# A change to a kernel

A Trainium2 kernel in raw Bass. Each change is traced through the code before it is run; then its result is given, and at the end why.

## The inputs

The reference program's inputs, by name, type and shape:

~~~text
L0_attn_x: float32 [4, 2048, 256]
L0_attn_sin: float32 [1369, 16]
L0_attn_cos: float32 [1369, 16]
L0_attn_w_qkv: float32 [256, 768]
L0_attn_b_qkv: float32 [768]
L0_attn_w_proj: float32 [256, 256]
L0_attn_b_proj: float32 [256]
L0_ffn_w_gate: float32 [704, 256]
L0_ffn_w_up: float32 [704, 256]
L0_ffn_w_down: float32 [256, 704]
~~~

## The kernel

This version passes the check below. Parts that the changes do not touch are left out, as marked.

~~~python
from contextlib import ExitStack
import concourse.bass as bass
from concourse import mybir
F32 = mybir.dt.float32
BF16 = mybir.dt.bfloat16
F32R = mybir.dt.float32r
I32 = mybir.dt.int32
ALU = mybir.AluOpType
ACT = mybir.ActivationFunctionType
AX = mybir.AxisListType
P = 128
B, N, C = 4, 2048, 256
H, DH = 16, 16
HALF = DH // 2
G = B * H
# ... lines 16 to 18 left out
FH = FF // 2
BLK = 16
CT = C // P
CHUNK = 512
CHUNKS = N // CHUNK
NCH = B * CHUNKS
KT = N // P
TILES = B * KT
SCALE = 0.25
EPS = 1e-5
PARTS = 2
STACK = 3 * DH
MROWS = 3
ROWS = MROWS + STACK
SROW = 64
# ... lines 34 to 40 left out
STEADY = 1.25 * 2.0 ** 22
TILES_S = KT * CHUNKS
PAIRS = TILES_S // 2
S_BANKS, T_BANKS, O_BANK = 4, 3, 7
# ... lines 45 to 50 left out
JOBS = X_JOBS + B * CT * CHUNKS
JOB_BUFS = 3
JOB_AT = list(range(X_JOBS)) + [H * (b + 1) + 4 + j for b in range(B - 1) for j in range(CT * CHUNKS)]
FIRST_LATE = len(JOB_AT)
LATE_FROM = 6
LATE_STORE = 10
LONG = 5
# ... lines 58 to 63 stand in the diff
    def __init__(self, eng, i):
        self.eng, self.i, self.products = eng, i, {}
    def __mul__(self, k):
        if k not in self.products:
            self.products[k] = self.eng.snap(self.i * k)
        return self.products[k]
class At:
    def __init__(self, i, c):
        self.i, self.c, self.u = i, c, c % UNROLL
    def times(self, k, plus=0):
        return self.i * (UNROLL * k) + (self.c * k + plus)
    def back(self, steps):
        return At(self.i, self.c - steps)
    def static(self, c):
        return isinstance(self.i, int) and self.c == c
    def quad(self, k, plus=0):
        return self.i * k + (self.c // UNROLL * k + plus)
def wait_after(eng, sem, value):
# ... lines 82 to 90 stand in the diff
def m_place(g):
    return 0 if g == 0 else 1 + (g - 1) * (TILES_S + 1) + M_AFTER + 1
# ... lines 93 to 99 stand in the diff
    if n.u != 3:
        return None
    if alone:
        return (n.back(-8), slice(4, 8)) if isinstance(n.i, int) and n.c >= TILES - 8 else None
    return n, slice(0, 8 if n.c >= 8 else 4)
def each_head(fn):
    for g in range(G):
        fn(At(0, g))
def layer_kernel(nc, x, xT, sinT, cosT, w_qk, w_v, b_qk, b_v, w_proj, b_proj, w_gate, w_up, w_down, eye, out):
    nc.disable_value_cache = True
    ctx = ExitStack()
    with ctx:
        def sb(name, shape, dt=F32):
            return ctx.enter_context(nc.sbuf_tensor(name, shape, dt))
        def sem(name):
            return ctx.enter_context(nc.semaphore(name))
# ... lines 116 to 119 left out
        att_dram = nc.dram_tensor("att", (G, DH + 1, N), F32, kind="Internal").ap()
        xb_dram = nc.dram_tensor("x_and_bias", (B * N, C), F32, kind="Internal").ap()
        scaled_dram = nc.dram_tensor("att_scaled", (B, CT, P, N), F32, kind="Internal").ap()
        inv_dram = nc.dram_tensor("inverse_sums", (G, N), F32, kind="Internal").ap()
        ps = ctx.enter_context(nc.psum_tensor("ps", [P, 8, 512], F32))
        ident = sb("ident", [P, P])
        ident16 = sb("ident16", [P, P], BF16)
        v_all = sb("v_all", [P, B * H * KT * DH])
        wgT = sb("wgT", [P, CT, FF])
        wuT = sb("wuT", [P, CT, FF])
        wdT = sb("wdT", [P, 6, C])
        wp = sb("wp", [P, CT, C])
# ... lines 132 to 183 left out
        at_r = [take(CT * P, "p (c t) -> p c t", c=CT) for _ in range(4)]
        jobs = [take(2 * CHUNK) for _ in range(JOB_BUFS)]
        xr_r = [take(C) for _ in range(4)]
        y_r = [take(C) for _ in range(LONG)]
        x1_r = [take(C) for _ in range(LONG)]
        xh_r = [take(C) for _ in range(4)]
        xm_r, xs_r = ([take(C) for _ in range(2)] for _ in range(2))
        xhT_r = [take(C, "p (c t) -> p c t", c=CT) for _ in range(2)]
# ... lines 192 to 195 left out
        std, rstd, shift, ln_t, ln_d, sums, var, power, steady = (take(8) for _ in range(9))
# ... lines 197 to 213 left out
        c_in = [sem(f"c_in{i}") for i in range(4)]
# ... lines 215 to 220 left out
        wt_psum, wt_out, b_const, bias_psum, bias_done = (sem(n) for n in (
# ... lines 222 to 225 left out
        s_psum, s_done, neg_max, m_step, m_split = (sem(n) for n in ("s_psum", "s_done", "neg_max", "m_step", "m_split"))
        mt_psum, mt_out, t_psum, p_ready = (sem(n) for n in ("mt_psum", "mt_out", "t_psum", "p_ready"))
        pv_step, v_staged, o_out, inverted = (sem(n) for n in ("pv_step", "v_staged", "o_out", "inverted"))
        proj_psum, y_done, y_step = (sem(n) for n in ("proj_psum", "y_done", "y_step"))
        var_step, root_done, ln_step, x1_done = (sem(n) for n in ("var_step", "root_done", "ln_step", "x1_done"))
        q_max, q_small, x_scaled, h_scaled, x_power, h_power, xq_step = (sem(n) for n in (
            "q_max", "q_small", "x_scaled", "h_scaled", "x_power", "h_power", "xq_step"))
        x_steady, h_steady = (sem(n) for n in ("x_steady", "h_steady"))
        xr_step, xh_done, xhT_psum, xhT_out = (sem(n) for n in ("xr_step", "xh_done", "xhT_psum", "xhT_out"))
        gu_psum, e_done, h_done = (sem(n) for n in ("gu_psum", "e_done", "h_done"))
        hq_step, hr_step, hq_done, hT_psum, hT_out, dn_psum = (sem(n) for n in (
            "hq_step", "hr_step", "hq_done", "hT_psum", "hT_out", "dn_psum"))
        y2_done, y2_step, o_done = (sem(n) for n in ("y2_done", "y2_step", "o_done"))
# ... lines 239 to 246 left out
        def _(sp):
# ... lines 248 to 265 left out
            sp.dma_start(ident[:, :], eye).then_inc(ident_in, 16)
            load_rows(wu_n, w_up, wffn_in[1])
            sp.dma_start(wd_n, w_down.rearrange("(r p) f -> p r f", p=P)).then_inc(wffn_in[2], 16)
            sp.dma_start(wp[:, :, :], w_proj.rearrange("(c p) n -> p c n", p=P)).then_inc(wp_in, 16)
# ... lines 270 to 296 left out
            def split_first(n):
                if n.c == FIRST_SPLIT:
                    wait_stores(sp, CHUNKS)
# ... lines 300 to 311 left out
            def load_maxima(g):
                sp.wait_ge(mt_out, g + 1)
                for j in range(MROWS):
                    sp.dma_start(qst[g % 2][j:j + 1, :].bitcast(F32),
                                 m_rows[g % 2][j * KT:(j + 1) * KT, :]).then_inc(m_in[g % 2], 16)
                    if g >= G - 2:
                        sp.dma_start(qst[g % 2][SROW + STACK + j:SROW + STACK + j + 1, :].bitcast(F32),
                                     m_rows[g % 2][j * KT:(j + 1) * KT, :]).then_inc(m_in[g % 2], 16)
            sp.wait_ge(b_const, 1)
# ... lines 321 to 329 left out
            def load_job(j):
# ... lines 331 to 339 left out
                b, ct, tokens = job_place(j)
# ... lines 341 to 347 left out
            def store_job(j):
# ... lines 349 to 353 left out
                else:
                    b, ct, tokens = job_place(j)
                    sp.dma_start(scaled_dram[b, ct, :, tokens], buf[:, 0:CHUNK]).then_inc(stored, 16)
            def head(bm, c):
                g = bm * 8 + c if isinstance(bm, int) else G // 2
                g1, g2, g3, bm_t, bm_s = (k if isinstance(bm, int) else sp.snap(k) for k in (
                    bm * 8 + (c - 1), bm * 8 + (c - 2), bm * 8 + (c - 3), bm + (c + 1) // 8, bm + (c + 2) // 8))
                if bm < G // 8 - 1:
                    if c == 0:
                        load_whole(bm + 1, 0)
                    if c == 2:
                        store_split(bm + 1, 0)
                    if c == 3:
                        load_whole(bm + 1, 1)
                    if c == 5:
                        store_split(bm + 1, 1)
                    if c == 6:
                        sp.wait_ge(split_out, 16 * PARTS * 2 * (bm + 2))
                if g < G - 1:
                    if g >= 1:
                        sp.wait_ge(t_psum, bm * (8 * TILES_S) + c * TILES_S)
                    load_t(bm_t, (c + 1) % 8)
                if g < G - 2:
                    sp.wait_ge(s_psum, bm * (8 * PAIRS) + (c + 1) * PAIRS)
                    load_s(bm_s, (c + 2) % 8)
                if 1 <= g <= G:
                    sp.wait_ge(o_out, bm * 8 + c)
                    for qb in range(CHUNKS):
                        sp.dma_start(att_dram[g1, :, qb * CHUNK:(qb + 1) * CHUNK],
                                     ost[(c - 1) % 2][32 * qb:32 * qb + DH + 1, :]).then_inc(o_store[(c - 1) % 2], 16)
                if 2 <= g <= G + 1:
                    if g >= 6:
                        sp.wait_ge(inv_out[(c - 2) % 4], bm * 32 + 16 * ((c - 6) // 4 + 1))
                    sp.wait_ge(o_store[c % 2], bm * (64 * CHUNKS) + 16 * CHUNKS * ((c - 2) // 2 + 2))
                    sp.dma_start(sum_t[(c - 2) % 4], att_dram[g2, DH, :].rearrange("(p t) -> p t", p=P)
                                 ).then_inc(sum_in[(c - 2) % 4], 16)
                if g >= 3:
                    sp.wait_ge(inverted, bm * 8 + (c - 2))
                    sp.dma_start(inv_dram[g3].rearrange("(p t) -> p t", p=P), sum_t[(c - 3) % 4]
                                 ).then_inc(inv_out[(c - 3) % 4], 16)
                if g - 2 in JOB_AT:
                    store_job(JOB_AT.index(g - 2))
                if g in JOB_AT:
                    load_job(JOB_AT.index(g))
                if g < G - 1:
                    load_maxima(g + 1)
            for c in range(8):
                head(0, c)
# ... lines 402 to 408 stand in the diff
                if n >= 4:
                    sp.wait_ge(y_done, n - 3)
                tokens = slice(n % KT * P, n % KT * P + P)
                sp.dma_start(at_r[c], scaled_dram[b].rearrange("c p t -> p c t")[:, :, tokens]).then_inc(c_in[c], 16)
                sp.dma_start(xr_r[c], xb_dram[n * P:(n + 1) * P, :]).then_inc(c_in[c], 16)
            def jobs_stored(count):
                for p in range(JOB_BUFS):
                    sp.wait_ge(job_out[p], 16 * ((count - p + JOB_BUFS - 1) // JOB_BUFS))
# ... lines 417 to 429 stand in the diff
                    if late + 2 < JOBS:
                        load_job(late + 2)
                if n == (B - 1) * KT:
                    jobs_stored(JOBS)
                load_tile(n)
        @block.tensor
        def _(pe):
            def transpose_weights(w):
                pe.wait_ge(ident_in, 16)
                pe.wait_ge(w_quant, 2 * w + 2)
                if w < 2:
                    groups = [(ct, r) for ct in range(CT) for r in ((0, 4), (4, 6))]
                else:
                    groups = [(hf, r) for hf in range(2) for r in range(CT)]
                for k, (a, r) in enumerate(groups):
                    n = 4 * w + k
                    wait_after(pe, wt_out, n - 1)
                    if w < 2:
                        for j in range(*r):
                            rows = min(P, FF - j * P)
                            mm = nc.tensor.transpose(ps[:, 6 + n % 2, (j - r[0]) * P:(j - r[0]) * P + rows],
                                                     (wg_n, wu_n)[w][0:rows, j, a * P:a * P + P], ident[0:rows, 0:rows])
                    else:
                        for j, (f0, nf) in enumerate(FK):
                            mm = nc.tensor.transpose(ps[0:nf, 6 + n % 2, j * P:j * P + P],
                                                     wd_n[:, r, a * FH + f0:a * FH + f0 + nf], ident[:, :])
                    mm.then_inc(wt_psum, 1)
            def weights(n):
# ... lines 458 to 460 left out
                if n.static(W_STEPS[2]):
# ... lines 462 to 464 left out
                    for c in range(CT):
                        mm = nc.tensor.matmul(ps[:, 6, 0:C], bv_cols[:, c], wp[:, c], start=(c == 0), stop=(c == CT - 1))
                    mm.then_inc(bias_psum, 1)
            pe.wait_ge(wa_in, 48)
            def project(n):
                p = n.u % 2
                pe.wait_ge(xt_in[p], n.quad(32, 16 * (n.u // 2 + 1)))
                for m in range(4):
                    wait_after(pe, qk_out, n.times(4, m - 3))
                    for c in range(CT):
                        mm = nc.tensor.matmul(ps[:, m, :], wqk[:, c, m * P:(m + 1) * P], xt[p][:, c],
                                              start=(c == 0), stop=(c == CT - 1))
                    mm.then_inc(qk_psum, 1)
                for v in range(2):
                    wait_after(pe, v_out, n.times(2, v - 1))
                    for t in range(2):
                        for c in range(CT):
                            mm = nc.tensor.matmul(ps[:, 4 + v, t * C:(t + 1) * C],
                                                  xt[p][:, c, (2 * v + t) * P:(2 * v + t + 1) * P], wv[:, c],
                                                  start=(c == 0), stop=(c == CT - 1))
                    mm.then_inc(v_psum, 1)
# ... lines 486 to 488 left out
            def s_tile(g, i):
                pair = i // 2
                if i == 0:
                    pe.wait_ge(s_in[g.u % 2], g.quad(128, 64 * (g.u // 2 + 1)))
                if i % 2 == 0 and not (g.static(0) and pair < 2):
                    pe.wait_ge(s_done, g.times(PAIRS, pair - 1))
                qt, kc = i // CHUNKS, i % CHUNKS
                q, k = qst[g.u % 2], kst[g.u % 2]
                mm = nc.tensor.matmul(ps[:, i % S_BANKS, :], q[SROW:SROW + STACK, qt * P:(qt + 1) * P],
                                      k[SROW:SROW + STACK, kc * CHUNK:(kc + 1) * CHUNK], start=True, stop=True)
                if i % 2:
                    mm.then_inc(s_psum, 1)
            def t_bank_free(place):
                back = place - T_BANKS
                if back == m_place(G):
# ... lines 504 to 506 left out
                g, i = divmod(back - 1, TILES_S + 1)
                if back == 0 or i == M_AFTER + 1:
                    pe.wait_ge(mt_out, 1 if back == 0 else g + 2)
                else:
                    pe.wait_ge(p_ready, g * TILES_S + i - (i > M_AFTER) + 1)
            def m_tile(g):
                pe.wait_ge(m_split, g + 1)
                t_bank_free(m_place(g))
                nc.tensor.transpose(ps[0:MROWS * KT, t_bank(m_place(g)), 0:P // 2].bitcast(BF16),
                                    mp[g % 2].rearrange("p j q -> p (j q)"), ident16[:, :]).then_inc(mt_psum, 1)
            def t_tile(g, kb, qb):
                i = kb * CHUNKS + qb
                if i == 0:
                    pe.wait_ge(t_in[g.u % 2], g.quad(128, 64 * (g.u // 2 + 1)))
# ... lines 521 to 530 stand in the diff
                    pe.wait_ge(ones_in, 32)
                nc.tensor.matmul(ps[:, bank_of_t(g.c, i), :], kst[g.u % 2][first:first + ROWS, kb * P:(kb + 1) * P],
                                 qst[g.u % 2][first:first + ROWS, qb * CHUNK:(qb + 1) * CHUNK],
                                 start=True, stop=True).then_inc(t_psum, 1)
            def pv(g, kb, half):
                if kb == 0 and half == 0:
                    pe.wait_ge(v_staged, g.times(1, 1))
                    wait_after(pe, o_out, g.times(1))
                if half == 0:
                    pe.wait_ge(p_ready, g.times(TILES_S, CHUNKS * (kb + 1)))
                first = half * CHUNK // 2
                for qb in range(CHUNKS):
                    mm = nc.tensor.matmul(ps[32 * qb:32 * qb + 32, O_BANK, first:first + CHUNK // 2], vs[g.u % 2][:, kb, :],
                                          pt[kb % 2][:, qb * CHUNK + first:qb * CHUNK + first + CHUNK // 2],
# ... lines 545 to 550 stand in the diff
                    for qb in range(CHUNKS):
                        i = kb * CHUNKS + qb + AHEAD
                        if i < TILES_S and not g.static(G - 1):
                            s_tile(nxt, i)
                        elif i >= TILES_S and not g.static(G - 1) and not g.static(G - 2):
                            s_tile(after, i - TILES_S)
                        t_tile(g, kb, qb)
                        if kb * CHUNKS + qb == M_AFTER and not g.static(G - 1):
                            m_tile(g.c + 1)
                        halves = [HALF_AFTER.index(qb)] if qb in HALF_AFTER else []
                        if g.static(G - 1):
                            halves = [0, 1] if qb == CHUNKS - 1 else []
                        for half in halves:
                            if kb:
# ... lines 565 to 570 stand in the diff
                s_tile(At(0, 1), i)
                if i == 7:
                    m_tile(0)
            pe.wait_ge(b_const, 2)
            pe.wait_ge(v_out, 2 * NCH)
            pe.wait_ge(bias_done, 1)
# ... lines 577 to 598 stand in the diff
                if not (isinstance(n.i, int) and n.c + 2 >= TILES):
                    pe.wait_ge(xhT_out, n.times(1, 3))
                for bank, tiles in ((1, LESS), (6, FULL)):
                    for j, k in enumerate(tiles):
                        f0, nf = k // 3 * FH + FK[k % 3][0], FK[k % 3][1]
                        mm = nc.tensor.transpose(ps[0:nf, bank, j * P:(j + 1) * P], hh_r[n.u][:, f0:f0 + nf], ident[:, :])
                    mm.then_inc(hT_psum, 1)
            def gate_up(n):
                pe.wait_ge(xhT_out, n.times(1, 1))
                for hf in range(2):
                    wait_after(pe, h_done, n.times(2, hf - 1))
                    for ct in range(CT):
                        for w, bank in ((wgT, 2 + 2 * hf), (wuT, 3 + 2 * hf)):
                            mm = nc.tensor.matmul(ps[:, bank, 0:FH], xhT_r[n.u % 2][:, ct], w[:, ct, hf * FH:(hf + 1) * FH],
# ... lines 613 to 618 stand in the diff
                        pe.wait_ge(hT_out, n.times(2, 1 + (j > 0)))
                    nf = FK[k % 3][1]
# ... lines 621 to 627 stand in the diff
                for w in range(3):
                    if not step.static(W_STEPS[w]):
                        continue
                    for k in range(4):
                        n = 4 * w + k
                        act.wait_ge(wt_psum, n + 1)
                        if w < 2:
                            ct, (c0, c1) = k // 2, ((0, 4 * P), (4 * P, FF))[k % 2]
                            nc.scalar.activation((wgT, wuT)[w][:, ct, c0:c1], ps[:, 6 + n % 2, 0:c1 - c0], ACT.Copy
                                                 ).then_inc(wt_out, 1)
                        else:
                            hf, r, nf = k // 2, k % 2, FK[2][1]
                            nc.scalar.activation(wdT[:, 3 * hf:3 * hf + 2, r * P:(r + 1) * P],
                                                 ps[:, 6 + n % 2, 0:2 * P].rearrange("p (j t) -> p j t", j=2), ACT.Copy)
                            nc.scalar.activation(wdT[0:nf, 3 * hf + 2, r * P:(r + 1) * P], ps[0:nf, 6 + n % 2, 2 * P:3 * P],
                                                 ACT.Copy).then_inc(wt_out, 1)
            act.wait_ge(prep, 3)
            act.wait_ge(wa_in, 48)
            def v_out_of_psum(n):
                for v in range(2):
                    k0 = n.u * 4 + 2 * v
                    dst = v_all[:, bass.ds(n.quad(H * KT * DH), H * KT * DH)].rearrange("p (h t d) -> p t h d", h=H, t=KT)
                    nc.scalar.activation(dst[:, k0:k0 + 2], ps[:, 4 + v, :].rearrange("p (t h d) -> p t h d", t=2, h=H),
                                         ACT.Copy).then_inc(v_out, 1)
            def qk_out_of_psum(n):
# ... lines 653 to 655 left out
                for m in range(4):
                    act.wait_ge(qk_psum, n.times(4, m + 1))
                    nc.scalar.activation(qx[n.c % 3][:, m], ps[:, m, :], ACT.Identity, bias=bqk[:, m:m + 1],
                                         scale=1.0 if m % 2 else SCALE).then_inc(qk_out, 1)
                    if m == 0 and not n.static(0):
# ... lines 661 to 663 left out
                for a, b in ((0, 64), (64, 0)):
                    nc.scalar.activation(rot[p][a:a + 64], qx[n.c % 3][b:b + 64], ACT.Copy).then_inc(rot_ready, 1)
            run_straight(NCH, [(0, qk_out_of_psum), (2, weights_out)])
            act.wait_ge(v_psum, 2 * NCH)
            v_out_of_psum(At(0, NCH - 1))
            act.sem_inc(o_store[0], 16 * CHUNKS)
            act.sem_inc(o_store[1], 16 * CHUNKS)
            def maxima(g):
                act.wait_ge(mt_psum, g + 1)
                if g >= 2:
                    act.wait_ge(m_in[g % 2], 16 * MROWS * (g // 2))
                nc.scalar.activation(m_rows[g % 2], ps[0:MROWS * KT, t_bank(m_place(g)), 0:P // 2].bitcast(BF16), ACT.Copy
                                     ).then_inc(mt_out, 1)
            def out_of_psum(g):
# ... lines 678 to 683 stand in the diff
                    for qb in range(CHUNKS):
                        i = kb * CHUNKS + qb
                        act.wait_ge(t_psum, g.times(TILES_S, i + 1))
                        nc.scalar.activation(pt[kb % 2][:, qb * CHUNK:(qb + 1) * CHUNK],
                                             ps[:, bank_of_t(g.c, i), :], ACT.Exp).then_inc(p_ready, 1)
                        if not g.static(0) and i == O_AFTER:
# ... lines 690 to 704 stand in the diff
                nc.scalar.activation(o_r[n.u], y2_r[n.c % LONG], ACT.Identity, bias=shift[:, 4 + n.u:5 + n.u],
                                     scale=rstd[:, 4 + n.u:5 + n.u]).then_inc(o_done, 1)
# ... lines 707 to 723 stand in the diff
                act.wait_ge(hT_psum, n.times(2, 1))
                nc.scalar.activation(hT_r[n.u % 2][0:nf, 0:2], ps[0:nf, 1, 0:2 * P].rearrange("p (k t) -> p k t", k=2),
                                     ACT.Copy).then_inc(hT_out, 1)
                act.wait_ge(hT_psum, n.times(2, 2))
                nc.scalar.activation(hT_r[n.u % 2][:, 2:6], ps[:, 6, :].rearrange("p (k t) -> p k t", k=4), ACT.Copy
                                     ).then_inc(hT_out, 1)
            def silu(n):
                wait_after(act, h_done, n.times(2, -2))
                for hf in range(2):
                    act.wait_ge(gu_psum, n.times(2, hf + 1))
# ... lines 734 to 741 stand in the diff
        def _(dve):
            def quantise(jobs):
                def v(a):
                    return a.rearrange("p (b e) -> p b e", e=BLK)
                def bc(a, blocks):
                    return a.unsqueeze(2).broadcast_to([P, blocks, BLK])
                for k in range(1, 9):
                    for x, xn, m, am, sc, inv, step, at, blocks in jobs:
# ... lines 750 to 753 left out
                        elif k == 2:
                            ins = nc.vector.tensor_scalar(inv, am, BELOW / 6.0, 1e-12 * BELOW, ALU.mult, ALU.max)
                        elif k == 3:
                            ins = nc.vector.tensor_scalar(sc, am, 1.0 / 6.0, 1e-12, ALU.mult, ALU.max)
                        elif k == 4:
                            ins = nc.vector.reciprocal(inv, inv)
                        elif k == 5:
                            ins = nc.vector.tensor_tensor(v(xn), v(x), bc(inv, blocks), ALU.mult)
                        elif k == 6:
                            ins = nc.vector.tensor_scalar(m.bitcast(I32), xn.bitcast(I32), EXPONENT, None, ALU.bitwise_and)
                        elif k == 7:
# ... lines 765 to 783 left out
            nc.vector.tensor_copy(ident16[:, :], ident[:, :]).then_inc(prep, 1)
            dve.wait_ge(wp_in, 48)
            nc.vector.tensor_copy(bv_cols[:, :, :], bv_t.unsqueeze(2).broadcast_to([P, CT, P])).then_inc(prep, 1)
# ... lines 787 to 797 left out
            def later_weights(n):
                for w in (1, 2):
                    if n.static(W_STEPS[w]):
                        quantise_weights(w)
            run_straight(NCH, [(1, rope), (0, times_cos), (0, later_weights)])
            dve.wait_ge(bias_psum, 1)
            nc.vector.tensor_tensor(bp_bc[:, :], ps[:, 6, 0:C], bp_bc[:, :], ALU.add).then_inc(bias_done, 1)
            def maxima(g):
                for i in range(PAIRS):
                    bank = 2 * i % S_BANKS
                    dve.wait_ge(s_psum, g.times(PAIRS, i + 1))
                    nc.vector.tensor_reduce(mx[g.u % 2][:, i // 2, i % 2:i % 2 + 1],
                                            ps[:, bank:bank + 2, :].rearrange("p b t -> p (b t)"), AX.X, ALU.max
                                            ).then_inc(s_done, 1)
                    if i == PAIRS - 1:
                        dve.wait_ge(s_done, g.times(PAIRS, i + 1))
                        nc.vector.tensor_reduce(nm[g.u % 2], mx[g.u % 2], AX.X, ALU.max, negate=True).then_inc(neg_max, 1)
                    if i == 23 and g.c >= 4:
                        invert_sums(g.back(4))
            def invert_sums(g):
# ... lines 818 to 827 stand in the diff
                    return
                e, cols = group
                at = lambda k: e.quad(VAR_STEPS, k)
                g_bn, g_var, g_sums, g_d = bn[:, cols], var[:, cols], sums[:, cols], ln_d[:, cols]
                if cols.start == 0:
                    dve.wait_ge(y_step, e.times(1, 1))
                if cols.stop == 8:
                    dve.wait_ge(y2_step, e.back(8).times(1, 1))
                nc.vector.tensor_tensor(g_d, g_bn[:, :, 1], g_bn[:, :, 4], ALU.subtract).then_inc(var_step, 1)
                nc.vector.tensor_tensor(g_var, g_bn[:, :, 2], g_bn[:, :, 5], ALU.add).then_inc(var_step, 1)
                nc.vector.tensor_tensor(g_sums, g_bn[:, :, 1], g_bn[:, :, 4], ALU.add).then_inc(var_step, 1)
                dve.wait_ge(var_step, at(1))
                nc.vector.tensor_tensor(g_d, g_d, g_d, ALU.mult).then_inc(var_step, 1)
                dve.wait_ge(var_step, at(2))
                nc.vector.tensor_scalar(g_var, g_var, 1.0 / C, EPS, ALU.mult, ALU.add).then_inc(var_step, 1)
                dve.wait_ge(var_step, at(5))
                nc.vector.scalar_tensor_tensor(out=g_var, in0=g_d, scalar=0.25, in1=g_var,
                                               op0=ALU.mult, op1=ALU.add).then_inc(var_step, 1)
            def inverse_std(n, alone):
                group = norm_group(n, alone)
                if not group:
                    return
                e, cols = group
                sd, t, r = std[:, cols], ln_t[:, cols], rstd[:, cols]
                def link(k, ins):
                    ins.then_inc(ln_step, 1)
                    dve.wait_ge(ln_step, e.quad(LN_STEPS, k))
                dve.wait_ge(root_done, e.quad(1, 1))
                if cols.start == 0:
                    wait_after(dve, x1_done, e.times(1, -3))
                if cols.stop == 8:
                    wait_after(dve, o_done, e.back(8).times(1, -3))
                link(1, nc.vector.tensor_tensor(t, sd, sd, ALU.mult))
                link(2, nc.vector.tensor_tensor(t, t, var[:, cols], ALU.mult))
                link(3, nc.vector.tensor_scalar(t, t, -0.5, 1.5, ALU.mult, ALU.add))
                link(4, nc.vector.tensor_tensor(r, sd, t, ALU.mult))
                nc.vector.scalar_tensor_tensor(out=shift[:, cols], in0=sums[:, cols], scalar=-0.5, in1=r,
                                               op0=ALU.mult, op1=ALU.mult).then_inc(ln_step, 1)
            def residual1(n):
                dve.wait_ge(proj_psum, n.times(1, 1))
                wait_after(dve, x1_done, n.times(1, 1 - LONG))
                nc.vector.tensor_tensor(y_r[n.c % LONG], ps[:, 0, 0:C], xr_r[n.u], ALU.add).then_inc(y_done, 1)
                dve.wait_ge(y_done, n.times(1, 1))
                nc.vector.bn_stats(bn[:, n.u], y_r[n.c % LONG]).then_inc(y_step, 1)
            def residual2(n):
                dve.wait_ge(dn_psum, n.times(1, 1))
                wait_after(dve, o_done, n.times(1, 1 - LONG))
                nc.vector.tensor_tensor(y2_r[n.c % LONG], ps[:, 7, 0:C], x1_r[n.c % LONG], ALU.add).then_inc(y2_done, 1)
                dve.wait_ge(y2_done, n.times(1, 1))
                nc.vector.bn_stats(bn[:, 4 + n.u], y2_r[n.c % LONG]).then_inc(y2_step, 1)
# ... lines 878 to 889 left out
            def largest_x(n):
                dve.wait_ge(x1_done, n.times(1, 1))
                wait_after(dve, xhT_psum, n.times(1, -3))
                wait_after(dve, xh_done, n.times(1, -1))
# ... lines 894 to 906 left out
            def powers_x(n):
                dve.wait_ge(x_scaled, n.times(1, 1))
                nc.vector.tensor_scalar(xm_r[n.u % 2].bitcast(I32), xh_r[n.u].bitcast(I32), POWER_BITS, TO_LARGE,
                                        ALU.bitwise_and, ALU.bitwise_xor).then_inc(x_power, 1)
# ... lines 911 to 914 left out
            def round_x(n):
                dve.wait_ge(x_power, n.times(1, 1))
# ... lines 917 to 922 left out
            def quantise_xh(n):
                p, h = n.u % 2, n.back(2)
                largest_x(n)
                if n.c < 2:
                    dve.wait_ge(q_max, n.c + 1)
                    scales(p, XB, n)
                    scale_x(n)
                    powers_x(n)
                    round_x(n)
                    return
                largest_h(h)
                dve.wait_ge(q_max, n.times(2, 0))
                scales(p, slice(0, HB.stop), n)
                scale_x(n)
                scale_h(h)
                powers_x(n)
                round_x(n)
                powers_h(h)
                round_h(h)
            def quantise_last_h(n):
                if n.static(TILES - 2) or n.static(TILES - 1):
                    largest_h(n)
                    dve.wait_ge(q_max, n.c + TILES + 1)
# ... lines 946 to 949 left out
            def silu_up(n):
                wait_after(dve, hT_psum, n.times(2, -6))
                for hf in range(2):
                    cols = slice(hf * FH, (hf + 1) * FH)
# ... lines 954 to 962 stand in the diff
            nc.gpsimd.memset(wu_n[LEFT:P, 5, :], 0.0).then_inc(w_pad, 1)
            def round_weights(w):
                pool.wait_ge(w_step, 8 * w + 8)
                v, sc = w_nat[w].rearrange("p (b e) -> p b e", e=BLK), w_sc[w].unsqueeze(2)
# ... lines 967 to 987 left out
            def later_weights(n):
                for w in (1, 2):
                    if n.static(W_STEPS[w]):
                        round_weights(w)
            run_straight(NCH, [(0, times_sin), (0, split_first), (0, later_weights)])
            wait_stores(pool, NCH)
            for s in range(2):
                mm = nc.gpsimd.memset(kst[s][0:MROWS, :].bitcast(F32), 1.0)
            mm.then_inc(b_const, 1)
            pool.wait_ge(b_const, 1)
            nc.gpsimd.memset(ones[:, :], 1.0)
            for p in range(2):
                nc.gpsimd.memset(vs[p][:, :, DH + 1:], 0.0)
                mm = nc.gpsimd.memset(vs[p][:, :, DH:DH + 1], 1.0)
# ... lines 1002 to 1007 stand in the diff
            def job(j):
                buf = jobs[j % JOB_BUFS]
                pool.wait_ge(job_in[j % JOB_BUFS], 32 * (j // JOB_BUFS + 1))
# ... lines 1011 to 1017 left out
            def split_maxima(g):
# ... lines 1019 to 1028 left out
                if g.c % 8 in SPLIT_AT and g.c // 8 < G // 8 - 1:
                    for piece in range(PIECES):
                        split(2 * (g.c // 8 + 1) + SPLIT_AT.index(g.c % 8), piece)
                if g.c - 2 in JOB_AT:
# ... lines 1033 to 1039 stand in the diff
                    job(j)
            def rounded(t, steady, sc, step, at, done, blocks):
                v = t.rearrange("p (b e) -> p b e", e=BLK)
                nc.gpsimd.tensor_tensor(t, t, steady, ALU.subtract).then_inc(step, 1)
                pool.wait_ge(step, at)
                nc.gpsimd.tensor_tensor(v, v, sc.unsqueeze(2).broadcast_to([P, blocks, BLK]), ALU.mult).then_inc(done, 1)
            def round_x(n):
                pool.wait_ge(xq_step, n.times(1, 1))
                pool.wait_ge(x_steady, n.times(1, 1))
                rounded(xh_r[n.u], xs_r[n.u % 2], q_sc[n.u % 2][:, XB], xr_step, n.times(1, 1), xh_done, C // BLK)
            def round_h(n):
                p, nb = n.u % 2, FH // BLK
                pool.wait_ge(hq_step, n.times(1, 1))
                pool.wait_ge(h_steady, n.times(1, 1))
                for hf in range(2):
# ... lines 1055 to 1063 stand in the diff
                    pool.wait_ge(var_step, e.quad(VAR_STEPS, VAR_STEPS))
                    wait_after(pool, ln_step, e.quad(LN_STEPS))
                    nc.gpsimd.tensor_tensor(std[:, cols], var[:, cols], power[:, cols], ALU.pow).then_inc(root_done, 1)
            run_straight(TILES, [(6, round_x), (2, lambda n: inverse_root(n, False)), (10, lambda n: inverse_root(n, True)),
                                 (8, round_h), (8, late_job)])
def kernel(**inputs):
# ... lines 1070 to 1077 left out
    arrays = {
# ... lines 1079 to 1085 left out
        "b_v": b[2 * C:].reshape(CT, P).T,
# ... lines 1087 to 1101 left out
~~~

## The check

Each version is built for the chip and then run in the instruction-level simulator with its race detector on. The run must end, and the outputs must be finite and agree with the reference within bounds. A version can fail by a data race, a semaphore race, a deadlock, NaN or inf, wrong values, a read of memory that it has not written, or a refusal by the build. The simulator fills memory that was never written with NaN and refuses most reads of bytes that still belong to an earlier tile. The race detector takes semaphore waits and drains, with what follows from them, as order. Queue order serves between TensorE's matmuls and transposes, except in the row-tile case below; on another engine it does not order a compute instruction's write after an earlier compute instruction's read, whatever the distance. It also counts as data races, when nothing orders them, two engines on one PSUM bank and 32-partition quadrant, reads included; two matmuls from different row tiles of one tiling mode into one bank and quadrant; and two Pool instructions in which different Q7 cores both read or both write the same 16 partitions, the cores being counted from each operand's start partition. A wait on an engine's compute instruction covers its earlier compute instructions. Most reads of SBUF or PSUM bytes last written under another tensor's name are refused, padding included.

## Change 1, to the kernel above

~~~diff
--- before.py
+++ after.py
@@ -58,6 +58,12 @@
 PIECES = 2
 FIRST_SPLIT = 5
 SPLIT_AT = (2, 5)
+PROJ_AT = (8, 12, 16, 20, 28, 34)
+TURN_AT = 51
+NORM_AT = (36, 39)
+STEADY_AT = (43, 49)
+TURNED_AT = 56
+LAST_BANKS, LAST_FROM = 5, 2
 VAR_STEPS = 6
 LN_STEPS = 5
 class Turn:
@@ -82,9 +88,9 @@
     if not isinstance(value, int) or value > 0:
         eng.wait_ge(sem, value)
 def run_straight(total, stages):
-    for s in range(total + max(lag for lag, _ in stages)):
-        for lag, fn in stages:
-            if 0 <= s - lag < total:
+    for s in range(total + max(stage[0] for stage in stages)):
+        for lag, fn, *begun in stages:
+            if sum(begun) <= s - lag < total:
                 fn(At(0, s - lag))
 def t_place(g, i):
     return 1 + g * (TILES_S + 1) + i + (i > M_AFTER)
@@ -93,7 +99,7 @@
 def t_bank(place):
     return S_BANKS + place % T_BANKS
 def bank_of_t(g, i):
-    return i % O_BANK if g == G - 1 else t_bank(t_place(g, i))
+    return LAST_FROM + i % LAST_BANKS if g == G - 1 else t_bank(t_place(g, i))
 def alone(g, i):
     return g * TILES_S + i + AHEAD >= (G - 1) * TILES_S
 def norm_group(n, alone):
@@ -402,7 +408,7 @@
             for bm in range(1, G // 8 - 1):
                 for c in range(8):
                     head(bm, c)
-            for c in range(8):
+            for c in range(7):
                 head(G // 8 - 1, c)
             def load_tile(n):
                 b, c = n // KT, n % 4
@@ -417,13 +423,17 @@
             jobs_stored(FIRST_LATE)
             for n in range(4):
                 load_tile(n)
+            head(G // 8 - 1, 7)
+            for n in range(4, 9):
+                load_tile(n)
             for c in range(3):
                 head(G // 8, c)
+                load_tile(9 + c)
             for p in range(2):
                 sp.wait_ge(o_store[p], 16 * CHUNKS * (G // 2 + 1))
             for j in range(FIRST_LATE, FIRST_LATE + 2):
                 load_job(j)
-            for n in range(4, TILES):
+            for n in range(12, TILES):
                 late = (n - LATE_FROM - LATE_STORE) // 2 + FIRST_LATE
                 if n % 2 == 0 and FIRST_LATE <= late < JOBS:
                     store_job(late)
@@ -521,10 +531,10 @@
                     pe.wait_ge(m_in[g.c % 2], 16 * MROWS * (g.c // 2 + 1) + (16 * MROWS if g.c >= G - 2 else 0))
                 if g.c < G - 1:
                     t_bank_free(t_place(g.c, i))
-                elif i < S_BANKS:
+                elif i < S_BANKS - LAST_FROM:
                     pe.wait_ge(s_done, G * PAIRS)
                 else:
-                    pe.wait_ge(p_ready, g.c * TILES_S + max(0, i - O_BANK + 1))
+                    pe.wait_ge(p_ready, g.c * TILES_S + max(0, i - LAST_BANKS + 1))
                 first = 0
                 if i % 2 and alone(g.c, i):
                     first = SROW
@@ -545,6 +555,20 @@
                                           start=(kb == 0 and half == 0), stop=(kb == KT - 1 and half == 1))
                 if half:
                     mm.then_inc(pv_step, 1)
+            def proj(n):
+                pe.wait_ge(c_in[n.u], n.quad(32, 32))
+                wait_after(pe, y_done, n.times(1))
+                for ct in range(CT):
+                    mm = nc.tensor.matmul(ps[:, 0, 0:C], at_r[n.u][:, ct], wp[:, ct], start=(ct == 0), stop=(ct == CT - 1))
+                mm.then_inc(proj_psum, 1)
+            def xT_tile(n):
+                pe.wait_ge(xh_done, n.times(1, 1))
+                wait_after(pe, xhT_out, n.times(1))
+                wait_after(pe, hT_out, n.times(2, -4))
+                for ct in range(CT):
+                    mm = nc.tensor.transpose(ps[:, 1, C + ct * P:C + (ct + 1) * P],
+                                             xh_r[n.u][:, ct * P:(ct + 1) * P], ident[:, :])
+                mm.then_inc(xhT_psum, 1)
             def head(g):
                 nxt, after = g.back(-1), g.back(-2)
                 for kb in range(KT):
@@ -565,6 +589,12 @@
                                 pv(g, kb - 1, half)
                             elif not g.static(0):
                                 pv(g.back(1), KT - 1, half)
+                        if g.static(G - 1):
+                            i = kb * CHUNKS + qb
+                            if i in PROJ_AT:
+                                proj(At(0, PROJ_AT.index(i)))
+                            if i == TURN_AT:
+                                xT_tile(At(0, 0))
             for i in range(TILES_S):
                 s_tile(At(0, 0), i)
             for i in range(AHEAD):
@@ -577,22 +607,6 @@
             each_head(head)
             for half in range(2):
                 pv(At(0, G - 1), KT - 1, half)
-            pe.wait_ge(o_out, G)
-            pe.wait_ge(s_done, G * PAIRS)
-            def proj(n):
-                pe.wait_ge(c_in[n.u], n.quad(32, 32))
-                wait_after(pe, y_done, n.times(1))
-                for ct in range(CT):
-                    mm = nc.tensor.matmul(ps[:, 0, 0:C], at_r[n.u][:, ct], wp[:, ct], start=(ct == 0), stop=(ct == CT - 1))
-                mm.then_inc(proj_psum, 1)
-            def xT_tile(n):
-                pe.wait_ge(xh_done, n.times(1, 1))
-                wait_after(pe, xhT_out, n.times(1))
-                wait_after(pe, hT_out, n.times(2, -4))
-                for ct in range(CT):
-                    mm = nc.tensor.transpose(ps[:, 1, C + ct * P:C + (ct + 1) * P],
-                                             xh_r[n.u][:, ct * P:(ct + 1) * P], ident[:, :])
-                mm.then_inc(xhT_psum, 1)
             def hT_tile(n):
                 pe.wait_ge(hq_done, n.times(2, 2))
                 wait_after(pe, hT_out, n.times(2))
@@ -613,6 +627,8 @@
                                                   start=(ct == 0), stop=(ct == CT - 1))
                     mm.then_inc(gu_psum, 1)
             def down(n):
+                if n.static(0):
+                    pe.wait_ge(o_out, G)
                 wait_after(pe, y2_done, n.times(1))
                 for j, k in enumerate(LESS + FULL):
                     if j in (0, len(LESS)):
@@ -621,7 +637,7 @@
                     mm = nc.tensor.matmul(ps[:, 7, 0:C], hT_r[n.u % 2][0:nf, j], wdT[0:nf, k],
                                           start=(j == 0), stop=(j == 5))
                 mm.then_inc(dn_psum, 1)
-            run_straight(TILES, [(7, xT_tile), (1, proj), (7, gate_up), (9, hT_tile), (9, down)])
+            run_straight(TILES, [(7, xT_tile, 1), (1, proj, len(PROJ_AT)), (7, gate_up), (9, hT_tile), (9, down)])
         @block.scalar
         def _(act):
             def weights_out(step):
@@ -678,6 +694,19 @@
                 act.wait_ge(pv_step, g.times(KT, KT))
                 act.wait_ge(o_store[g.u % 2], g.quad(32 * CHUNKS, 16 * CHUNKS * (g.u // 2 + 1)))
                 nc.scalar.activation(ost[g.u % 2], ps[:, O_BANK, :], ACT.Copy).then_inc(o_out, 1)
+            def norm1(n):
+                act.wait_ge(ln_step, n.quad(LN_STEPS, LN_STEPS))
+                wait_after(act, y2_done, n.times(1, 1 - LONG))
+                nc.scalar.activation(x1_r[n.c % LONG], y_r[n.c % LONG], ACT.Identity, bias=shift[:, n.u:n.u + 1],
+                                     scale=rstd[:, n.u:n.u + 1]).then_inc(x1_done, 1)
+            def steady_x(n):
+                act.wait_ge(x_power, n.times(1, 1))
+                nc.scalar.activation(xs_r[n.u % 2], xm_r[n.u % 2], ACT.Identity, bias=steady[:, 0:1]).then_inc(x_steady, 1)
+            def xT_out(n):
+                act.wait_ge(xhT_psum, n.times(1, 1))
+                wait_after(act, gu_psum, n.times(2, -2))
+                nc.scalar.activation(xhT_r[n.u % 2], ps[:, 1, C:2 * C].rearrange("p (c t) -> p c t", c=CT),
+                                     ACT.Copy).then_inc(xhT_out, 1)
             def head(g):
                 for kb in range(KT):
                     wait_after(act, pv_step, g.times(KT, kb - 1))
@@ -690,15 +719,17 @@
                             out_of_psum(g.back(1))
                         if i == M_AFTER and not g.static(G - 1):
                             maxima(g.c + 1)
+                        if g.static(G - 1):
+                            if i in NORM_AT:
+                                norm1(At(0, NORM_AT.index(i)))
+                            if i in STEADY_AT:
+                                steady_x(At(0, STEADY_AT.index(i)))
+                            if i == TURNED_AT:
+                                xT_out(At(0, 0))
             maxima(0)
+            act.wait_ge(b_const, 3)
             each_head(head)
             out_of_psum(At(0, G - 1))
-            act.wait_ge(b_const, 3)
-            def norm1(n):
-                act.wait_ge(ln_step, n.quad(LN_STEPS, LN_STEPS))
-                wait_after(act, y2_done, n.times(1, 1 - LONG))
-                nc.scalar.activation(x1_r[n.c % LONG], y_r[n.c % LONG], ACT.Identity, bias=shift[:, n.u:n.u + 1],
-                                     scale=rstd[:, n.u:n.u + 1]).then_inc(x1_done, 1)
             def norm2(n):
                 act.wait_ge(ln_step, n.quad(LN_STEPS, 3 * LN_STEPS))
                 wait_after(act, out_st[n.u], n.quad(16))
@@ -707,17 +738,9 @@
             def store_out(n):
                 act.wait_ge(o_done, n.times(1, 1))
                 act.dma_start(out[bass.ds(n.times(P), P), :], o_r[n.u]).then_inc(out_st[n.u], 16)
-            def steady_x(n):
-                act.wait_ge(x_power, n.times(1, 1))
-                nc.scalar.activation(xs_r[n.u % 2], xm_r[n.u % 2], ACT.Identity, bias=steady[:, 0:1]).then_inc(x_steady, 1)
             def steady_h(n):
                 act.wait_ge(h_power, n.times(1, 1))
                 nc.scalar.activation(hs_r[n.u % 2], hm_r[n.u % 2], ACT.Identity, bias=steady[:, 0:1]).then_inc(h_steady, 1)
-            def xT_out(n):
-                act.wait_ge(xhT_psum, n.times(1, 1))
-                wait_after(act, gu_psum, n.times(2, -2))
-                nc.scalar.activation(xhT_r[n.u % 2], ps[:, 1, C:2 * C].rearrange("p (c t) -> p c t", c=CT),
-                                     ACT.Copy).then_inc(xhT_out, 1)
             def hT_out_of_psum(n):
                 wait_after(act, dn_psum, n.times(1, -1))
                 nf = FK[2][1]
@@ -734,8 +757,8 @@
                     nc.scalar.activation(e_r[n.u % 2][:, hf * FH:(hf + 1) * FH], ps[:, 2 + 2 * hf, 0:FH], ACT.Silu
                                          ).then_inc(e_done, 1)
             run_straight(TILES, [
-                (6, norm1), (14, norm2), (7, xT_out), (14, store_out),
-                (6, steady_x), (8, steady_h), (7, silu), (9, hT_out_of_psum)])
+                (6, norm1, 2), (14, norm2), (7, xT_out, 1), (14, store_out),
+                (6, steady_x, 2), (8, steady_h), (7, silu), (9, hT_out_of_psum)])
             for c in range(4):
                 act.wait_ge(out_st[c], 16 * TILES // 4)
         @block.vector
@@ -818,10 +841,7 @@
                 dve.wait_ge(sum_in[g.u], g.quad(16, 16))
                 nc.vector.reciprocal(sum_t[g.u], sum_t[g.u]).then_inc(inverted, 1)
             each_head(maxima)
-            for g in range(G - 4, G):
-                invert_sums(At(0, g))
-            dve.wait_ge(pv_step, G * KT)
-            dve.wait_ge(o_out, G)
+            invert_sums(At(0, G - 4))
             def variance(n, alone):
                 group = norm_group(n, alone)
                 if not group:
@@ -954,9 +974,22 @@
                     dve.wait_ge(e_done, n.times(2, hf + 1))
                     nc.vector.tensor_tensor(hh_r[n.u][:, cols], ps[:, 3 + 2 * hf, 0:FH], e_r[n.u % 2][:, cols],
                                             ALU.mult).then_inc(h_done, 1)
+            def late_sums(n):
+                if n.c < 2:
+                    invert_sums(At(0, G - 2 + n.c))
+            for n in range(4):
+                residual1(At(0, n))
+            variance(At(0, 3), False)
+            inverse_std(At(0, 3), False)
+            invert_sums(At(0, G - 3))
+            quantise_xh(At(0, 0))
+            residual1(At(0, 4))
+            residual1(At(0, 5))
+            quantise_xh(At(0, 1))
             run_straight(TILES, [
-                (2, residual1), (3, lambda n: inverse_std(n, False)), (11, lambda n: inverse_std(n, True)), (6, quantise_xh), (8, quantise_last_h), (10, residual2),
-                (2, lambda n: variance(n, False)), (10, lambda n: variance(n, True)), (7, silu_up)])
+                (2, residual1, 6), (3, lambda n: inverse_std(n, False), 4), (11, lambda n: inverse_std(n, True)),
+                (6, quantise_xh, 2), (8, quantise_last_h), (10, residual2),
+                (2, lambda n: variance(n, False), 4), (10, lambda n: variance(n, True)), (7, silu_up), (8, late_sums)])
         @block.gpsimd
         def _(pool):
             nc.gpsimd.memset(wg_n[LEFT:P, 5, :], 0.0)
@@ -1002,6 +1035,9 @@
             mm.then_inc(b_const, 1)
             pool.wait_ge(v_out, 2 * NCH)
             pool.wait_ge(b_const, 2)
+            nc.gpsimd.memset(power[:, :], -0.5)
+            nc.gpsimd.memset(steady[:, :], STEADY).then_inc(b_const, 1)
+            pool.wait_ge(b_const, 3)
             def stage_v(g):
                 nc.gpsimd.tensor_copy(vs[g.u % 2][:, :, 0:DH], v_all[:, bass.ds(g.times(KT * DH), KT * DH)]
                                       .rearrange("p (t d) -> p t d", t=KT)).then_inc(v_staged, 1)
@@ -1033,7 +1069,6 @@
                     job(JOB_AT.index(g.c - 2))
             pool.wait_ge(bias_done, 1)
             each_head(split_maxima)
-            pool.wait_ge(pv_step, G * KT)
             def late_job(n):
                 j = (n.c - LATE_FROM) // 2 + FIRST_LATE
                 if n.c % 2 == 0 and FIRST_LATE <= j < JOBS:
@@ -1055,9 +1090,6 @@
                     cols = slice(hf * FH, (hf + 1) * FH)
                     rounded(hh_r[n.u][:, cols], hs_r[p][:, cols], q_sc[p][:, HB.start + hf * nb:HB.start + (hf + 1) * nb], hr_step,
                             n.times(2, hf + 1), hq_done, nb)
-            nc.gpsimd.memset(power[:, :], -0.5)
-            nc.gpsimd.memset(steady[:, :], STEADY).then_inc(b_const, 1)
-            pool.wait_ge(b_const, 3)
             def inverse_root(n, alone):
                 if group := norm_group(n, alone):
                     e, cols = group
~~~

### Trace

1. The hunks, in order.
   - Constants: PROJ_AT, TURN_AT, NORM_AT, STEADY_AT, TURNED_AT, LAST_BANKS=5 and LAST_FROM=2 are added.
   - `run_straight` takes an optional third field, the number of trips already begun.
   - `bank_of_t`: the last head's tiles use banks 2..6 instead of 0..6.
   - SP: head 63 moves after load_tile(0..3). Loads 4..8 follow it, and 9..11 follow heads 64..66, one after each.
   - `t_tile`: the bank-free waits of the last head change.
   - PE: `proj` and `xT_tile` move up. `proj(0..5)` and `xT_tile(0)` run inside head 63 (PSUM banks 0 and 1). The waits on o_out and s_done are removed, and o_out moves into `down(0)`.
   - Act: `norm1`, `steady_x` and `xT_out` move up and run inside head 63. The b_const wait moves before the heads.
   - DVE: the waits on pv_step and o_out go. A hand-ordered opening is added, as is `late_sums`.
   - Pool: the `power` and `steady` memsets move early, and its pv_step wait goes.

2. `bank_of_t` and the waits of head 63. The sizes are KT=16, CHUNKS=4, TILES_S=64, G=64, PAIRS=32.
   - Tiles 0 and 1 take banks 2 and 3, which are S banks, behind `s_done` G*PAIRS = 2048.
   - Tiles 2, 3 and 4 take banks 4, 5 and 6 behind p_ready 63*64+0, so every earlier exp has read its bank.
   - Tile 5 returns to bank 2 behind p_ready 63*64+1, the exp of tile 0. Tile 63 reuses tile 58's bank behind 63*64+59, which is tile 58.
   - Could two row tiles meet in a bank? Tiles i and i+5 have opposite parity, but the exp between them orders them. The counts are right.

3. Banks 0 and 1 under the moved `proj` and `xT_tile`. Is bank 0 still being read by DVE's `maxima`? The first tile of head 63 has already made PE wait for `s_done` 2048, and head 63 emits no s_tile. Bank 0 is then rewritten only behind `wait_after(pe, y_done, n.times(1))`. That closes the PSUM side.

4. Pool's early memsets. `b_const` reaches 1, then 2 (Pool waits for 2), then 3 on the `steady` memset, which follows the `power` memset on the same queue. Act waits for 3 before the heads, ahead of any `steady_x`, and Pool waits for 3 before `power` is used. Where `take(8)` lies relative to the earlier buffers is in left-out lines, so no overlap is shown.

5. SP order.
   - Head 62 stores no job, and the last job before the late ones is stored at g=61 (job head 59). So `jobs_stored(FIRST_LATE)` can be met after head 62.
   - Head 63 waits for o_out 63, for the sums store, and for `inverted` 7*8+5 = 61. The 61st inversion is head 60, which is `invert_sums(At(0, G - 4))`, first in the new DVE opening.
   - Ahead of that `inverted` wait head 63 loads the sums of head 61, which `invert_sums(At(0, G - 3))` needs.
   - load_tile(4) needs y_done 1 and load_tile(8) needs y_done 5. Loads 4 and 5 need only y_done 1 and 2, so SP can reach them once `residual1(0)` and `residual1(1)` have run.

6. `begun` counts.
   - PE `proj` begins at 6 and `xT_tile` at 1, matching 6 and 1 in head 63.
   - Act `norm1` and `steady_x` begin at 2 and `xT_out` at 1, also matching.
   - DVE `residual1` begins at 6. `inverse_std` and `variance` begin at 4, since group 3 is done by hand. `quantise_xh` begins at 2.
   - `late_sums` inverts G-2 and G-1, so every head is inverted once, in order.

7. DVE's hand-ordered opening. Does `residual1(4)` overwrite `bn[:, 0]` while `variance(3)` still reads it? `variance` waits for its own `var_step` at(5), which comes after the three reads of bn, so that write is ordered.

8. Now the cross-engine order inside head 63. PROJ_AT = (8, 12, 16, 20, 28, 34).
   - proj(0) at tile 8 has no y_done wait. proj(1) at 12 waits for y_done 1, proj(2) at 16 for 2, proj(3) at 20 for 3.
   - DVE's `for n in range(4): residual1(At(0, n))` meets these in step. After residual1(3), y_done is 4.
   - proj(4) at tile 28 waits for c_in[0] = 64 (load 4) and y_done 4. Both arrive.
   - proj(5) at tile 34 waits for c_in[1] = 64 (load 5, behind y_done 2) and, by `wait_after(pe, y_done, n.times(1))`, for y_done 5. With i=0 and c=5, `times(1)` is 0 + 5 = 5.

9. Who gives the fifth y_done? Only `residual1(At(0, 4))`. On DVE's queue it stands after `variance`, `inverse_std`, `invert_sums(At(0, G - 3))` and `quantise_xh(At(0, 0))`.
   - `quantise_xh` opens with `largest_x(0)`, whose first line is `dve.wait_ge(x1_done, n.times(1, 1))`, so it needs x1_done 1.
   - The Trainium skill states that the VectorE queue is strict FIFO, so nothing behind that wait runs before it is met.

10. Who gives x1_done 1? Only `norm1(0)`, and Act issues it at `if i in NORM_AT` with NORM_AT = (36, 39), so at i=36. That line comes after the exp of tile 36, which waits for `act.wait_ge(t_psum, g.times(TILES_S, i + 1))` = 63*64+37. The 37th t_psum of head 63 is added by `t_tile` i=36.

11. Does PE issue tile 36 before proj(5)? In `head`, `t_tile(g, kb, qb)` for i=34 runs, and then `if i in PROJ_AT: proj(...)` runs in the same trip. Tiles 35 and 36 come in later trips.
   - Matmuls start in program order; only weight loads are pulled ahead on TensorE, as the Trainium skill's TensorE page says. So tile 36 stays behind the y_done 5 wait.

12. Could another path supply either count?
   - `norm1` in Act's later `run_straight` begins at trip 2 and stands after each_head, so it gives no earlier x1_done.
   - `residual1` in DVE's `run_straight` begins at 6 and stands later on the queue.
   - The printed code never adds to y_done or x1_done elsewhere, and both are named for exactly these producers. Had an unprinted line added to y_done, the `y_done` count used in `load_tile` and `residual1` itself would be shifted.
   - The ring is closed: PE proj(5) waits for DVE residual1(4). That is behind `largest_x(0)`, which waits for Act norm1(0). That is behind exp 36, which waits for PE tile 36, behind proj(5).

13. The rest, briefly. Had the ring not existed, xT_tile(0) at 51 would need xh_done 1 from Pool `round_x(0)`, which needs x_steady from Act at 43, and Act's xT_out at 56 would follow it. That order is consistent. `down(0)` carries the o_out wait for bank 7.

14. Weighing: the bank remap, the early memsets and the SP reorder close on the printed waits. The unseen overlap of taken buffers gives a possible race or wrong values. The ring of step 12 does not depend on timing: tile 34 of the last head is reached on every schedule, and none of the four waits can then be met. The forecast is a run that stops with PE, Act and DVE waiting on one another.

Verdict before the run: it deadlocks (chance of passing: 3 in 100).

### Result

The version deadlocked.

~~~text
DeadlockException: Deadlock detected!
simulate(): machine quiescent with 23 timeline(s) still parked — deadlock:
  core 0 I-1976: parked on SemWait { wait: SyncWait { sync_type: semaphore, id: 180, ant_name: Some("y_done"), wait_mode: sem_ge_imm, wait_value: Some(5), wait_reg: None }, receive_overhead_ns: 0 }
  core 0 I-26603: parked on SemWait { wait: SyncWait { sync_type: semaphore, id: 180, ant_name: Some("y_done"), wait_mode: sem_ge_imm, wait_value: Some(5), wait_reg: None }, receive_overhead_ns: 29 }
  core 0 I-38958: parked on SemWait { wait: SyncWait { sync_type: semaphore, id: 173, ant_name: Some("t_psum"), wait_mode: sem_ge_imm, wait_value: Some(4068), wait_reg: None }, receive_overhead_ns: 8 }
  core 0 I-45145: parked on SemWait { wait: SyncWait { sync_type: semaphore, id: 185, ant_name: Some("x1_done"), wait_mode: sem_ge_imm, wait_value: Some(1), wait_reg: None }, receive_overhead_ns: 7 }
[cut]
~~~

## Trying a fix

Step 12's ring is the fault: `y_done` 5 is `proj(5)`'s wait (and `load_tile(8)`'s), `x1_done` 1 is `largest_x(0)`'s, and `t_psum` 4068 = 63*64+36 is exp 35, before `norm1(0)`. Moving `residual1(At(0, 4))` before `quantise_xh(At(0, 0))` supplies the fifth count.

~~~diff
--- before.py
+++ after.py
@@ -983,6 +983,6 @@
             inverse_std(At(0, 3), False)
             invert_sums(At(0, G - 3))
+            residual1(At(0, 4))
             quantise_xh(At(0, 0))
-            residual1(At(0, 4))
             residual1(At(0, 5))
             quantise_xh(At(0, 1))
~~~

`residual1(4)` needs only `proj(4)` at tile 28; its `x1_done` wait has value 0. So `y_done` 5 arrives before tile 36 is needed. `y_r[4]` is fresh, and the `var_step` waits already order its write of `bn[:, 0]`. `residual1(5)` needs `x1_done` 1, which tile 36 now gives, and steps 43, 49, 51 and 56 then follow. The main risk is a race that the deadlock hid, between early work and head buffers placed in left-out lines. Chance of passing: 77 in 100.

The patched version passed the check.

The pass bears out the forecast, and the race it feared did not show in the check; the patched version was not run on a chip. The patch cures the fault by removing one link of the ring and adds no wait. The PE and Act work that the change moved into head 63 stays there. On DVE's queue `quantise_xh(At(0, 0))` now stands behind `residual1(At(0, 4))`, and so behind `proj(4)`. The printed code shows no second place to mend.

## Why change 1 failed

The rule comes from the code and the Trainium skill: VectorE and ScalarE queues are strict FIFO, matmuls start in program order, and unsatisfiable waits hang. A chip would hang too. Before the change every `proj` stood after PE's heads, so no exp waited behind one. DVE's `run_straight` also listed `residual1` at lag 2 ahead of `quantise_xh` at lag 6, which put `residual1` of tile 4 before `quantise_xh` of tile 0.

The trace in hindsight. The verdict was right, and for the real cause. Steps 9 to 11 decided it. Step 10's exp of tile 36 is a link in the ring, while Act actually stops one tile earlier, which agrees with step 11's "Tiles 35 and 36 come in later trips".

Step 12's claim about other adders rested partly on lines left out; the parked waits settle it. Step 4 left the placement of `take(8)` open, and step 13 judged the later chain consistent. The patched version keeps both and passes, which settles them for the check only. Step 14 speaks of four waits, but the ring of step 12 has three semaphore waits: `y_done` 5 on PE, `x1_done` 1 on DVE and the `t_psum` wait on Act. The trace named no second fault.

To carry over. When work of a later phase is threaded into an earlier loop on several in-order engines, follow each new wait to its producer, list every wait ahead of that producer on its own queue, and check that none needs, directly or through the waits of other queues, an instruction that stands behind the first wait on its own queue.
